# Two-layer sparse autoencoder: joint ReLU encoder, per-layer decoder, split-precision matmuls

A Trainium2 kernel in raw Bass, and a series of changes to it. Each change is traced through the code, then its result is given.

The batch of 512 is the moving dimension, and each matmul runs over chunks of 128 contraction rows: 16 chunks in each of four encoder passes and 32 in each of two decoder passes, with every pass filling the eight banks of `sums`. Sync loads weight chunks into the eight slots of `w_raw`. For each chunk the Scalar engine rounds the operands into `w_hi` and `v_hi`, the Vector engine subtracts to get `w_lo` and `v_lo` (four slots each), and the Tensor engine accumulates three products per bank. The semaphores `w_loaded`, `hi_done`, `lo_done` and `tile_multiplied` count chunks through these stages and free the slots again. After each pass the Scalar engine drains the banks with bias (and ReLU in the encoder), raising `bank_drained`, and Sync stores the decoder results from `out_sb`.

## The reference

~~~python
import numpy as np
import jax
import jax.numpy as jnp
def _softmax(x, axis=-1):
    return jax.nn.softmax(x, axis=axis)
def _gelu(x):
    return jax.nn.gelu(x, approximate=True)
def _silu(x):
    return jax.nn.silu(x)
def _sigmoid(x):
    return jax.nn.sigmoid(x)
def _layernorm(x, axis=-1, eps=1e-05):
    m = jnp.mean(x, axis=axis, keepdims=True)
    v = jnp.var(x, axis=axis, keepdims=True)
    return (x - m) / jnp.sqrt(v + eps)
def _scatter_add(tgt, idx, src, axis=0):
    return tgt.at[idx].add(src)
def _segment_sum(src, seg, n):
    return jax.ops.segment_sum(src, seg, n)
kernel_name = 'mk_rec_standalone_d1_rec_r8_7edb0b'
def setup_inputs(seed: int=0):
    np.random.seed(seed)
    _w = jnp.asarray
    def _rec_inputs():
        import jax
        import jax.numpy as jnp
        _rk = jax.random.key(seed)
        r_x = -0.000520686 + 1.00062 * jax.random.normal(jax.random.fold_in(_rk, 1), (512, 2, 1024), jnp.float32)
        return r_x
    r_x = _rec_inputs()
    def _L0_rec_setup():
        import jax, jax.numpy as jnp
        import numpy as np
        B, L, D, F = (1024, 2, 1024, 4096)
        key = jax.random.key(seed)
        k1, k2, k3 = jax.random.split(key, 3)
        scale = 1.0 / np.sqrt(D)
        x = jax.random.normal(k1, (B, L, D), dtype=jnp.float32)
        W_enc = jax.random.normal(k2, (L, D, F), dtype=jnp.float32) * scale
        b_enc = jnp.zeros((F,), dtype=jnp.float32)
        W_dec = jax.random.normal(k3, (L, F, D), dtype=jnp.float32) * scale
        b_dec = jnp.zeros((L, D), dtype=jnp.float32)
        return {'x': x, 'W_enc': W_enc, 'b_enc': b_enc, 'W_dec': W_dec, 'b_dec': b_dec}
    _L0_rec_all = _L0_rec_setup()
    _L0_rec_in = {k: v for k, v in _L0_rec_all.items() if k in ('W_enc', 'b_enc', 'W_dec', 'b_dec')}
    del _L0_rec_all
    return {'r_x': r_x, 'L0_rec_W_enc': _L0_rec_in['W_enc'], 'L0_rec_b_enc': _L0_rec_in['b_enc'], 'L0_rec_W_dec': _L0_rec_in['W_dec'], 'L0_rec_b_dec': _L0_rec_in['b_dec']}
def reference(r_x, L0_rec_W_enc, L0_rec_b_enc, L0_rec_W_dec, L0_rec_b_dec):
    import jax
    import jax.numpy as jnp
    def _L0_rec_ref(x, W_enc, b_enc, W_dec, b_dec):
        import jax, jax.numpy as jnp
        import numpy as np
        B, L, D, F = (1024, 2, 1024, 4096)
        f = jax.nn.relu(jnp.einsum('bld,ldf->bf', x, W_enc) + b_enc)
        x_hat = jnp.einsum('bf,lfd->bld', f, W_dec) + b_dec
        return x_hat
    y = _L0_rec_ref(r_x, L0_rec_W_enc, L0_rec_b_enc, L0_rec_W_dec, L0_rec_b_dec)
    return y
_drawn_inputs = setup_inputs
def setup_inputs(seed=0):
    import zlib
    import numpy as np
    out = dict(_drawn_inputs(seed))
    spreads = {'L0_rec_b_enc': (0.0, 0.1), 'L0_rec_b_dec': (0.0, 0.1)}
    factors = {}
    for name, (base, spread) in spreads.items():
        noise = np.random.default_rng([zlib.crc32(name.encode()), seed]).standard_normal(out[name].shape)
        drawn = base * np.exp(spread * noise) if base else spread * noise
        out[name] = jnp.asarray(drawn.astype(out[name].dtype))
    for name, factor in factors.items():
        out[name] = (out[name] * factor).astype(out[name].dtype)
    return out
~~~

## The kernel

This version passes the check below.

~~~python
from contextlib import ExitStack
import concourse.bass as bass
from concourse import mybir
def autoencoder_kernel(nc, xT, w_enc, b_enc, w_dec, b_dec, outT):
    F32 = mybir.dt.float32
    F32R = mybir.dt.float32r
    ACT = mybir.ActivationFunctionType
    ALU = mybir.AluOpType
    P = 128
    K, B = xT.shape
    LAYERS, F, D = w_dec.shape
    BANKS = 8
    W = BANKS * P
    ENC_K, DEC_K = K // P, F // P
    ENC_PASSES, DEC_PASSES = F // W, LAYERS * D // W
    assert D == W and B == 512
    ENC_CHUNKS = ENC_PASSES * ENC_K
    SPLIT = 4
    RAW = 8
    AHEAD = SPLIT - 1
    assert ENC_K % RAW == 0 and DEC_K % RAW == 0 and RAW % SPLIT == 0
    PIECES = 4
    PIECE = W // PIECES
    WARM = 8
    ENC_ROUNDS, DEC_ROUNDS = ENC_K // RAW, DEC_K // RAW
    DEC_FIRST = ENC_PASSES * ENC_ROUNDS
    w_enc = w_enc.rearrange("l d f -> (l d) f")
    with ExitStack() as ctx:
        def sbuf(name, shape, dt=F32):
            return ctx.enter_context(nc.sbuf_tensor(name, shape, dt))
        def sem(name):
            return ctx.enter_context(nc.semaphore(name))
        x_sb = sbuf("x_sb", [P, ENC_K, B])
        f_sb = sbuf("f_sb", [P, DEC_K, B])
        w_raw = sbuf("w_raw", [P, RAW, W])
        w_hi = sbuf("w_hi", [P, SPLIT, W], F32R)
        w_lo = sbuf("w_lo", [P, SPLIT, W], F32R)
        v_hi = sbuf("v_hi", [P, SPLIT, B], F32R)
        v_lo = sbuf("v_lo", [P, SPLIT, B], F32R)
        out_sb = sbuf("out_sb", [P, BANKS, B])
        zeros = sbuf("zeros", [P, B], mybir.dt.bfloat16)
        b_enc_sb = sbuf("b_enc_sb", [P, DEC_K])
        b_dec_sb = sbuf("b_dec_sb", [P, DEC_PASSES * BANKS])
        sums = ctx.enter_context(nc.psum_tensor("sums", [P, BANKS, B], F32))
        w_loaded = [sem(f"w_loaded{s}") for s in range(RAW)]
        x_loaded = [sem(f"x_loaded{j}") for j in range(ENC_K)]
        bias_loaded = sem("bias_loaded")
        piece_loaded = [sem(f"piece_loaded{q}") for q in range(PIECES - 1)]
        hi_begun = sem("hi_begun")
        lo_begun = sem("lo_begun")
        zeros_set = sem("zeros_set")
        hi_done = sem("hi_done")
        lo_done = sem("lo_done")
        tile_multiplied = sem("tile_multiplied")
        bank_drained = sem("bank_drained")
        stored = [sem(f"stored{m}") for m in range(BANKS)]
        block = ctx.enter_context(nc.Block())
        @block.sync
        def _(sp):
            def load_w(src, rounds, j):
                if type(rounds) is not int or rounds * RAW + j >= RAW:
                    sp.wait_ge(lo_done, rounds * RAW + (j - RAW + 1))
                sp.dma_start(w_raw[:, j % RAW, :], src).then_inc(w_loaded[j % RAW], 16)
            def store(h):
                for m in range(BANKS):
                    sp.wait_ge(bank_drained, (ENC_PASSES + h) * BANKS + m + 1)
                    row = (h * BANKS + m) * P
                    sp.dma_start(outT[row:row + P, :], out_sb[:, m, :]).then_inc(stored[m], 16)
            for j in range(ENC_K):
                sp.dma_start(x_sb[:, j, :], xT[j * P:(j + 1) * P, :]).then_inc(x_loaded[j], 16)
                if j > 0:
                    load_w(w_enc[j * P:(j + 1) * P, 0:W], 0, j)
                else:
                    for q in range(PIECES):
                        cols = slice(q * PIECE, (q + 1) * PIECE)
                        sp.dma_start(w_raw[:, 0, cols], w_enc[0:P, cols]).then_inc(
                            piece_loaded[q] if q < PIECES - 1 else w_loaded[0], 16)
            sp.dma_start(b_enc_sb[:], b_enc).then_inc(bias_loaded, 16)
            sp.dma_start(b_dec_sb[:], b_dec).then_inc(bias_loaded, 16)
            with sp.Fori(1, ENC_PASSES) as g:
                for j in range(ENC_K):
                    load_w(w_enc[j * P:(j + 1) * P, bass.ds(g * W, W)], g * ENC_ROUNDS, j)
            for h in range(DEC_PASSES):
                first = DEC_FIRST + h * DEC_ROUNDS
                for j in range(RAW):
                    load_w(w_dec[h, j * P:(j + 1) * P, :], first, j)
                if h > 0:
                    store(h - 1)
                with sp.Fori(1, DEC_ROUNDS) as r:
                    for j in range(RAW):
                        load_w(w_dec[h, bass.ds(r * (RAW * P) + j * P, P), :], r + first, j)
            store(DEC_PASSES - 1)
            for m in range(BANKS):
                sp.wait_ge(stored[m], DEC_PASSES * 16)
        @block.scalar
        def _(act):
            def hi(v, rounds, j):
                act.wait_ge(w_loaded[j % RAW], (rounds + (j // RAW + 1)) * 16)
                if type(rounds) is not int or rounds * RAW + j >= SPLIT:
                    act.wait_ge(tile_multiplied, rounds * (RAW * BANKS) + (j + 1 - SPLIT) * BANKS)
                nc.scalar.copy(v_hi[:, j % SPLIT, :], v)
                nc.scalar.copy(w_hi[:, j % SPLIT, :], w_raw[:, j % RAW, :]).then_inc(hi_done, 1)
            def hi_x(rounds, j):
                act.wait_ge(x_loaded[j], 16)
                hi(x_sb[:, j, :], rounds, j)
            def drain_encoder(g, rounds):
                act.wait_ge(bias_loaded, 32)
                for m in range(BANKS):
                    act.wait_ge(tile_multiplied, rounds * (RAW * BANKS) + (m + 1 - BANKS))
                    tile = g * BANKS + m
                    nc.scalar.activation(f_sb[:, bass.ds(tile, 1), :], sums[:, m:m + 1, :], ACT.Relu,
                                         bias=b_enc_sb[:, bass.ds(tile, 1)]).then_inc(bank_drained, 1)
            def drain_decoder(h):
                rounds = DEC_FIRST + (h + 1) * DEC_ROUNDS
                for m in range(BANKS):
                    act.wait_ge(tile_multiplied, rounds * (RAW * BANKS) + (m + 1 - BANKS))
                    if h > 0:
                        act.wait_ge(stored[m], h * 16)
                    tile = h * BANKS + m
                    nc.scalar.activation(out_sb[:, m, :], sums[:, m, :], ACT.Identity,
                                         bias=b_dec_sb[:, tile:tile + 1]).then_inc(bank_drained, 1)
            act.wait_ge(x_loaded[0], 16)
            nc.scalar.copy(v_hi[:, 0, :], x_sb[:, 0, :]).then_inc(hi_begun, 1)
            for q in range(PIECES):
                cols = slice(q * PIECE, (q + 1) * PIECE)
                act.wait_ge(piece_loaded[q] if q < PIECES - 1 else w_loaded[0], 16)
                nc.scalar.copy(w_hi[:, 0, cols], w_raw[:, 0, cols]).then_inc(
                    hi_begun if q < PIECES - 1 else hi_done, 1)
            for j in range(1, SPLIT):
                hi_x(0, j)
            with act.Fori(0, ENC_PASSES - 1) as g:
                for j in range(SPLIT, ENC_K):
                    hi_x(g * ENC_ROUNDS, j)
                for j in range(AHEAD):
                    hi_x((g + 1) * ENC_ROUNDS, j)
                drain_encoder(g, (g + 1) * ENC_ROUNDS)
                hi_x((g + 1) * ENC_ROUNDS, AHEAD)
            for j in range(SPLIT, ENC_K):
                hi_x((ENC_PASSES - 1) * ENC_ROUNDS, j)
            act.wait_ge(bank_drained, (ENC_PASSES - 1) * BANKS)
            for j in range(AHEAD):
                hi(f_sb[:, j, :], DEC_FIRST, j)
            drain_encoder(ENC_PASSES - 1, DEC_FIRST)
            act.wait_ge(bank_drained, ENC_PASSES * BANKS)
            for h in range(DEC_PASSES):
                first = DEC_FIRST + h * DEC_ROUNDS
                for j in range(AHEAD, RAW):
                    hi(f_sb[:, j, :], first, j)
                with act.Fori(1, DEC_ROUNDS) as r:
                    for j in range(RAW):
                        hi(f_sb[:, bass.ds(r * RAW + j, 1), :], r + first, j)
                if h + 1 < DEC_PASSES:
                    for j in range(AHEAD):
                        hi(f_sb[:, j, :], first + DEC_ROUNDS, j)
                drain_decoder(h)
        @block.vector
        def _(dve):
            def lo(v, rounds, j):
                dve.wait_ge(hi_done, rounds * RAW + (j + 1))
                nc.vector.tensor_tensor(v_lo[:, j % SPLIT, :], v, v_hi[:, j % SPLIT, :].bitcast(F32),
                                        ALU.subtract)
                nc.vector.tensor_tensor(w_lo[:, j % SPLIT, :], w_raw[:, j % RAW, :],
                                        w_hi[:, j % SPLIT, :].bitcast(F32),
                                        ALU.subtract).then_inc(lo_done, 1)
            nc.vector.memset(zeros[:], 0.0).then_inc(zeros_set, 1)
            dve.wait_ge(hi_begun, 1)
            nc.vector.tensor_tensor(v_lo[:, 0, :], x_sb[:, 0, :], v_hi[:, 0, :].bitcast(F32),
                                    ALU.subtract).then_inc(lo_begun, 1)
            for q in range(PIECES):
                cols = slice(q * PIECE, (q + 1) * PIECE)
                if q < PIECES - 1:
                    dve.wait_ge(hi_begun, q + 2)
                else:
                    dve.wait_ge(hi_done, 1)
                nc.vector.tensor_tensor(w_lo[:, 0, cols], w_raw[:, 0, cols], w_hi[:, 0, cols].bitcast(F32),
                                        ALU.subtract).then_inc(lo_begun if q < PIECES - 1 else lo_done, 1)
            for j in range(1, ENC_K):
                lo(x_sb[:, j, :], 0, j)
            with dve.Fori(1, ENC_PASSES) as g:
                for j in range(ENC_K):
                    lo(x_sb[:, j, :], g * ENC_ROUNDS, j)
            for h in range(DEC_PASSES):
                first = DEC_FIRST + h * DEC_ROUNDS
                with dve.Fori(0, DEC_ROUNDS) as r:
                    for j in range(RAW):
                        lo(f_sb[:, bass.ds(r * RAW + j, 1), :], r + first, j)
        @block.tensor
        def _(pe):
            def multiply(rounds, j, start=False, stop=False, drained=None):
                pe.wait_ge(hi_done, rounds * RAW + (j + 1))
                pe.wait_ge(lo_done, rounds * RAW + (j + 1))
                s = j % SPLIT
                for m in range(BANKS):
                    if drained is not None:
                        pe.wait_ge(bank_drained, drained + (m + 1))
                    cols = slice(m * P, (m + 1) * P)
                    out = sums[:, m, :]
                    nc.tensor.matmul(out, w_hi[:, s, cols], v_hi[:, s, :], start=start, stop=False)
                    nc.tensor.matmul(out, w_hi[:, s, cols], v_lo[:, s, :], start=False, stop=False)
                    nc.tensor.matmul(out, w_lo[:, s, cols], v_hi[:, s, :], start=False,
                                     stop=stop).then_inc(tile_multiplied, 1)
            pe.wait_ge(zeros_set, 1)
            for _ in range(WARM):
                nc.tensor.matmul(sums[:, BANKS - 1, :], zeros[:, 0:P], zeros[:], start=True, stop=True)
            for m in range(BANKS):
                q = m * P // PIECE
                if q < PIECES - 1:
                    pe.wait_ge(hi_begun, q + 2)
                else:
                    pe.wait_ge(hi_done, 1)
                cols = slice(m * P, (m + 1) * P)
                out = sums[:, m, :]
                nc.tensor.matmul(out, w_hi[:, 0, cols], v_hi[:, 0, :], start=True, stop=False)
                if m == 0:
                    pe.wait_ge(lo_begun, 1)
                nc.tensor.matmul(out, w_hi[:, 0, cols], v_lo[:, 0, :], start=False, stop=False)
                if q < PIECES - 1:
                    pe.wait_ge(lo_begun, q + 2)
                else:
                    pe.wait_ge(lo_done, 1)
                nc.tensor.matmul(out, w_lo[:, 0, cols], v_hi[:, 0, :], start=False,
                                 stop=False).then_inc(tile_multiplied, 1)
            with pe.Fori(0, ENC_PASSES) as g:
                for j in range(1, ENC_K):
                    multiply(g * ENC_ROUNDS, j, stop=j == ENC_K - 1)
                multiply((g + 1) * ENC_ROUNDS, 0, start=True, drained=g * BANKS)
            for h in range(DEC_PASSES):
                first = DEC_FIRST + h * DEC_ROUNDS
                if h > 0:
                    multiply(first, 0, start=True, drained=(ENC_PASSES + h - 1) * BANKS)
                for j in range(1, RAW):
                    multiply(first, j)
                with pe.Fori(1, DEC_ROUNDS - 1) as r:
                    for j in range(RAW):
                        multiply(r + first, j)
                for j in range(RAW):
                    multiply(first + DEC_ROUNDS - 1, j, stop=j == RAW - 1)
def kernel(r_x, L0_rec_W_enc, L0_rec_b_enc, L0_rec_W_dec, L0_rec_b_dec):
    import numpy as np
    import concourse.bacc as bacc
    from concourse.bass_utils import run_bass_kernel_spmd
    x, w_enc, b_enc, w_dec, b_dec = (np.asarray(a) for a in (
        r_x, L0_rec_W_enc, L0_rec_b_enc, L0_rec_W_dec, L0_rec_b_dec))
    batch, layers, width = x.shape
    arrays = {
        "xT": np.ascontiguousarray(x.reshape(batch, layers * width).T),
        "w_enc": np.ascontiguousarray(w_enc),
        "b_enc": np.ascontiguousarray(b_enc.reshape(-1, 128).T),
        "w_dec": np.ascontiguousarray(w_dec),
        "b_dec": np.ascontiguousarray(b_dec.reshape(-1, 128).T),
    }
    nc = bacc.Bacc("TRN2", target_bir_lowering=False, num_devices=1)
    args = [nc.dram_tensor(name, a.shape, mybir.dt.from_np(a.dtype), kind="ExternalInput").ap()
            for name, a in arrays.items()]
    out = nc.dram_tensor("outT", (layers * width, batch), mybir.dt.float32, kind="ExternalOutput").ap()
    autoencoder_kernel(nc, *args, out)
    result = run_bass_kernel_spmd(nc, [arrays], core_ids=[0])
    outT = result.results[0]["outT"]
    return np.ascontiguousarray(outT.T).reshape(batch, layers, width)
~~~

## The check

Each version is built for the chip and then run in the instruction-level simulator with its race detector on. The run must end, and the outputs must be finite and agree with the reference within bounds. A version can fail by a data race (a PSUM bank conflict among them), a semaphore race, a deadlock, NaN or inf, wrong values, a read of memory that it has not written, or a refusal by the build. The simulator fills memory that was never written with NaN and refuses most reads of bytes that still belong to an earlier tile.

## Change 1, to the kernel above

~~~diff
--- before.py
+++ after.py
@@ -14,7 +14,6 @@
     ENC_K, DEC_K = K // P, F // P
     ENC_PASSES, DEC_PASSES = F // W, LAYERS * D // W
     assert D == W and B == 512
-    ENC_CHUNKS = ENC_PASSES * ENC_K
     SPLIT = 4
     RAW = 8
     AHEAD = SPLIT - 1
@@ -47,6 +46,7 @@
         bias_loaded = sem("bias_loaded")
         piece_loaded = [sem(f"piece_loaded{q}") for q in range(PIECES - 1)]
         hi_begun = sem("hi_begun")
+        hi_helped = sem("hi_helped")
         lo_begun = sem("lo_begun")
         zeros_set = sem("zeros_set")
         hi_done = sem("hi_done")
@@ -120,8 +120,8 @@
                     nc.scalar.activation(out_sb[:, m, :], sums[:, m, :], ACT.Identity,
                                          bias=b_dec_sb[:, tile:tile + 1]).then_inc(bank_drained, 1)
             act.wait_ge(x_loaded[0], 16)
-            nc.scalar.copy(v_hi[:, 0, :], x_sb[:, 0, :]).then_inc(hi_begun, 1)
-            for q in range(PIECES):
+            nc.scalar.copy(v_hi[:, 0, 0:B // 2], x_sb[:, 0, 0:B // 2]).then_inc(hi_begun, 1)
+            for q in range(1, PIECES):
                 cols = slice(q * PIECE, (q + 1) * PIECE)
                 act.wait_ge(piece_loaded[q] if q < PIECES - 1 else w_loaded[0], 16)
                 nc.scalar.copy(w_hi[:, 0, cols], w_raw[:, 0, cols]).then_inc(
@@ -163,14 +163,19 @@
                                         w_hi[:, j % SPLIT, :].bitcast(F32),
                                         ALU.subtract).then_inc(lo_done, 1)
             nc.vector.memset(zeros[:], 0.0).then_inc(zeros_set, 1)
+            dve.wait_ge(piece_loaded[0], 16)
+            nc.vector.tensor_copy(w_hi[:, 0, 0:PIECE], w_raw[:, 0, 0:PIECE]).then_inc(hi_helped, 1)
+            dve.wait_ge(x_loaded[0], 16)
+            nc.vector.tensor_copy(v_hi[:, 0, B // 2:], x_sb[:, 0, B // 2:]).then_inc(hi_helped, 1)
             dve.wait_ge(hi_begun, 1)
+            dve.wait_ge(hi_helped, 2)
             nc.vector.tensor_tensor(v_lo[:, 0, :], x_sb[:, 0, :], v_hi[:, 0, :].bitcast(F32),
                                     ALU.subtract).then_inc(lo_begun, 1)
             for q in range(PIECES):
                 cols = slice(q * PIECE, (q + 1) * PIECE)
-                if q < PIECES - 1:
-                    dve.wait_ge(hi_begun, q + 2)
-                else:
+                if 0 < q < PIECES - 1:
+                    dve.wait_ge(hi_begun, q + 1)
+                elif q == PIECES - 1:
                     dve.wait_ge(hi_done, 1)
                 nc.vector.tensor_tensor(w_lo[:, 0, cols], w_raw[:, 0, cols], w_hi[:, 0, cols].bitcast(F32),
                                         ALU.subtract).then_inc(lo_begun if q < PIECES - 1 else lo_done, 1)
@@ -199,27 +204,7 @@
                     nc.tensor.matmul(out, w_hi[:, s, cols], v_lo[:, s, :], start=False, stop=False)
                     nc.tensor.matmul(out, w_lo[:, s, cols], v_hi[:, s, :], start=False,
                                      stop=stop).then_inc(tile_multiplied, 1)
-            pe.wait_ge(zeros_set, 1)
-            for _ in range(WARM):
-                nc.tensor.matmul(sums[:, BANKS - 1, :], zeros[:, 0:P], zeros[:], start=True, stop=True)
-            for m in range(BANKS):
-                q = m * P // PIECE
-                if q < PIECES - 1:
-                    pe.wait_ge(hi_begun, q + 2)
-                else:
-                    pe.wait_ge(hi_done, 1)
-                cols = slice(m * P, (m + 1) * P)
-                out = sums[:, m, :]
-                nc.tensor.matmul(out, w_hi[:, 0, cols], v_hi[:, 0, :], start=True, stop=False)
-                if m == 0:
-                    pe.wait_ge(lo_begun, 1)
-                nc.tensor.matmul(out, w_hi[:, 0, cols], v_lo[:, 0, :], start=False, stop=False)
-                if q < PIECES - 1:
-                    pe.wait_ge(lo_begun, q + 2)
-                else:
-                    pe.wait_ge(lo_done, 1)
-                nc.tensor.matmul(out, w_lo[:, 0, cols], v_hi[:, 0, :], start=False,
-                                 stop=False).then_inc(tile_multiplied, 1)
+            multiply(0, 0, start=True)
             with pe.Fori(0, ENC_PASSES) as g:
                 for j in range(1, ENC_K):
                     multiply(g * ENC_ROUNDS, j, stop=j == ENC_K - 1)
~~~

The Tensor engine's warm-up and piecewise first chunk become `multiply(0, 0, start=True)`, while the Vector engine copies the first quarter of `w_hi` and the right half of `v_hi` for that chunk. Two things are to be checked: whether the waits on `hi_done` and `lo_done` in `multiply` cover the parts counted by `hi_helped`, and whether the Vector engine's `hi_begun` thresholds match the remaining Scalar copies.

For chunk 0 the Scalar engine copies the left half of `v_hi` (`hi_begun` 1) and pieces 1, 2 and 3 of `w_hi` (`hi_begun` 2 and 3, then `hi_done` 1). The Vector engine copies piece 0 and the right half, raising `hi_helped` to 2, and passes `dve.wait_ge(hi_helped, 2)` before its first subtraction. `multiply` waits for `hi_done` 1 and `lo_done` 1. The piece-3 subtraction raises `lo_done`; it stands behind that wait and behind the other subtractions in a queue that the Trainium skill's page "PSUM — Partial Sum Buffer" calls strict FIFO. So `lo_done` covers the helped parts. Eight increments bring `tile_multiplied` to 8, which chunk 4 awaits before reusing slot 0.

The `v_lo` subtraction waits for `hi_begun` 1, the left half. Piece 0 needs only the Vector engine's own copy. Piece 1 waits for `hi_begun` 2, piece 2 for 3 and piece 3 for `hi_done` 1, each raised by the copy being read. Nothing reads `zeros` any more, and every bank opens with `start=True`.

Verdict: it passes the check.

Result: the version passed the check.

## Change 2, to the kernel above

~~~diff
--- before.py
+++ after.py
@@ -134,8 +134,7 @@
                 for j in range(AHEAD):
                     hi_x((g + 1) * ENC_ROUNDS, j)
                 drain_encoder(g, (g + 1) * ENC_ROUNDS)
-                hi_x((g + 1) * ENC_ROUNDS, AHEAD)
-            for j in range(SPLIT, ENC_K):
+            for j in range(AHEAD, ENC_K):
                 hi_x((ENC_PASSES - 1) * ENC_ROUNDS, j)
             act.wait_ge(bank_drained, (ENC_PASSES - 1) * BANKS)
             for j in range(AHEAD):
~~~

The Scalar engine's `hi_x` call for chunk `AHEAD` after `drain_encoder` is removed from the encoder loop, and the loop after it now starts at `AHEAD` instead of `SPLIT`. Two things are to be checked: whether every encoder pass has each of its `ENC_K` chunks split exactly once, and whether `hi_done` reaches each count that `lo` and `multiply` wait for with the matching chunk in the slot.

`ENC_PASSES` is 4, `ENC_K` 16 and `AHEAD` 3. Before the loop the Scalar engine splits chunks 0 to 3 of pass 0. Trips g = 0, 1, 2 split chunks 4 to 15 of pass g and chunks 0 to 2 of pass g + 1. The loop after them splits chunks 3 to 15 of pass 3. Chunk 3 of passes 1 and 2 is never split, so the encoder raises `hi_done` 62 times for 64 chunks. The decoder adds 64, and the total is 126.

`lo` and `multiply` still count 128 chunks. From chunk 3 of pass 1 on they are released by a later chunk's copy, and for that chunk they find chunk 15 of pass 0 in slot 3. That spoils sums, but values are compared only once the run ends.

The three chunks copied ahead of each earlier drain hide the shortage of two. In the last decoder pass, the Vector and Tensor engines need `hi_done` 127 for the next-to-last chunk. `tile_multiplied` stays at 126 × 8 = 1008. The Scalar engine has no copy left and waits in `drain_decoder(1)` for 1024 + 1 - 8 = 1017. Sync waits in `store` for `bank_drained` 41 at 40.

Verdict: it deadlocks.

Result: the version deadlocked.

~~~text
DeadlockException: Deadlock detected!
simulate(): machine quiescent with 5 timeline(s) still parked — deadlock:
  The program has branches, so an instruction said to be still to come may never run.
  Core 0: PE is stuck at I-3378 (EventSemaphore, just before kernel.py:197): hi_done (Sem131) is 126 and must be >= 127. Everything found on this core that adds to it has run; ACT I-1196 (TensorCopy, kernel.py:102) is the last in program order.
  Core 0: DVE is stuck at I-3529 (FusedRegOps, just before kernel.py:159): hi_done (Sem131) is 126 and must be >= 127. Everything found on this core that adds to it has run; ACT I-1196 (TensorCopy, kernel.py:102) is the last in program order.
[cut]
~~~

## Change 3, on top of change 1

~~~diff
--- before.py
+++ after.py
@@ -14,6 +14,7 @@
     ENC_K, DEC_K = K // P, F // P
     ENC_PASSES, DEC_PASSES = F // W, LAYERS * D // W
     assert D == W and B == 512
+    ENC_CHUNKS = ENC_PASSES * ENC_K
     SPLIT = 4
     RAW = 8
     AHEAD = SPLIT - 1
@@ -37,18 +38,12 @@
         v_hi = sbuf("v_hi", [P, SPLIT, B], F32R)
         v_lo = sbuf("v_lo", [P, SPLIT, B], F32R)
         out_sb = sbuf("out_sb", [P, BANKS, B])
-        zeros = sbuf("zeros", [P, B], mybir.dt.bfloat16)
         b_enc_sb = sbuf("b_enc_sb", [P, DEC_K])
         b_dec_sb = sbuf("b_dec_sb", [P, DEC_PASSES * BANKS])
         sums = ctx.enter_context(nc.psum_tensor("sums", [P, BANKS, B], F32))
         w_loaded = [sem(f"w_loaded{s}") for s in range(RAW)]
         x_loaded = [sem(f"x_loaded{j}") for j in range(ENC_K)]
         bias_loaded = sem("bias_loaded")
-        piece_loaded = [sem(f"piece_loaded{q}") for q in range(PIECES - 1)]
-        hi_begun = sem("hi_begun")
-        hi_helped = sem("hi_helped")
-        lo_begun = sem("lo_begun")
-        zeros_set = sem("zeros_set")
         hi_done = sem("hi_done")
         lo_done = sem("lo_done")
         tile_multiplied = sem("tile_multiplied")
@@ -68,13 +63,7 @@
                     sp.dma_start(outT[row:row + P, :], out_sb[:, m, :]).then_inc(stored[m], 16)
             for j in range(ENC_K):
                 sp.dma_start(x_sb[:, j, :], xT[j * P:(j + 1) * P, :]).then_inc(x_loaded[j], 16)
-                if j > 0:
-                    load_w(w_enc[j * P:(j + 1) * P, 0:W], 0, j)
-                else:
-                    for q in range(PIECES):
-                        cols = slice(q * PIECE, (q + 1) * PIECE)
-                        sp.dma_start(w_raw[:, 0, cols], w_enc[0:P, cols]).then_inc(
-                            piece_loaded[q] if q < PIECES - 1 else w_loaded[0], 16)
+                load_w(w_enc[j * P:(j + 1) * P, 0:W], 0, j)
             sp.dma_start(b_enc_sb[:], b_enc).then_inc(bias_loaded, 16)
             sp.dma_start(b_dec_sb[:], b_dec).then_inc(bias_loaded, 16)
             with sp.Fori(1, ENC_PASSES) as g:
@@ -119,23 +108,15 @@
                     tile = h * BANKS + m
                     nc.scalar.activation(out_sb[:, m, :], sums[:, m, :], ACT.Identity,
                                          bias=b_dec_sb[:, tile:tile + 1]).then_inc(bank_drained, 1)
-            act.wait_ge(x_loaded[0], 16)
-            nc.scalar.copy(v_hi[:, 0, 0:B // 2], x_sb[:, 0, 0:B // 2]).then_inc(hi_begun, 1)
-            for q in range(1, PIECES):
-                cols = slice(q * PIECE, (q + 1) * PIECE)
-                act.wait_ge(piece_loaded[q] if q < PIECES - 1 else w_loaded[0], 16)
-                nc.scalar.copy(w_hi[:, 0, cols], w_raw[:, 0, cols]).then_inc(
-                    hi_begun if q < PIECES - 1 else hi_done, 1)
-            for j in range(1, SPLIT):
+            for j in range(AHEAD):
                 hi_x(0, j)
             with act.Fori(0, ENC_PASSES - 1) as g:
-                for j in range(SPLIT, ENC_K):
+                for j in range(AHEAD, ENC_K):
                     hi_x(g * ENC_ROUNDS, j)
                 for j in range(AHEAD):
                     hi_x((g + 1) * ENC_ROUNDS, j)
                 drain_encoder(g, (g + 1) * ENC_ROUNDS)
-                hi_x((g + 1) * ENC_ROUNDS, AHEAD)
-            for j in range(SPLIT, ENC_K):
+            for j in range(AHEAD, ENC_K):
                 hi_x((ENC_PASSES - 1) * ENC_ROUNDS, j)
             act.wait_ge(bank_drained, (ENC_PASSES - 1) * BANKS)
             for j in range(AHEAD):
@@ -162,26 +143,7 @@
                 nc.vector.tensor_tensor(w_lo[:, j % SPLIT, :], w_raw[:, j % RAW, :],
                                         w_hi[:, j % SPLIT, :].bitcast(F32),
                                         ALU.subtract).then_inc(lo_done, 1)
-            nc.vector.memset(zeros[:], 0.0).then_inc(zeros_set, 1)
-            dve.wait_ge(piece_loaded[0], 16)
-            nc.vector.tensor_copy(w_hi[:, 0, 0:PIECE], w_raw[:, 0, 0:PIECE]).then_inc(hi_helped, 1)
-            dve.wait_ge(x_loaded[0], 16)
-            nc.vector.tensor_copy(v_hi[:, 0, B // 2:], x_sb[:, 0, B // 2:]).then_inc(hi_helped, 1)
-            dve.wait_ge(hi_begun, 1)
-            dve.wait_ge(hi_helped, 2)
-            nc.vector.tensor_tensor(v_lo[:, 0, :], x_sb[:, 0, :], v_hi[:, 0, :].bitcast(F32),
-                                    ALU.subtract).then_inc(lo_begun, 1)
-            for q in range(PIECES):
-                cols = slice(q * PIECE, (q + 1) * PIECE)
-                if 0 < q < PIECES - 1:
-                    dve.wait_ge(hi_begun, q + 1)
-                elif q == PIECES - 1:
-                    dve.wait_ge(hi_done, 1)
-                nc.vector.tensor_tensor(w_lo[:, 0, cols], w_raw[:, 0, cols], w_hi[:, 0, cols].bitcast(F32),
-                                        ALU.subtract).then_inc(lo_begun if q < PIECES - 1 else lo_done, 1)
-            for j in range(1, ENC_K):
-                lo(x_sb[:, j, :], 0, j)
-            with dve.Fori(1, ENC_PASSES) as g:
+            with dve.Fori(0, ENC_PASSES) as g:
                 for j in range(ENC_K):
                     lo(x_sb[:, j, :], g * ENC_ROUNDS, j)
             for h in range(DEC_PASSES):
~~~

The piecewise start is removed from the Sync, Scalar and Vector streams, so chunk 0 takes the ordinary path, and the Scalar encoder loops run from `AHEAD`. Two things are to be checked: whether the Scalar engine splits every chunk of every encoder pass exactly once, and whether the first chunk's load, split and `multiply` are ordered by `x_loaded`, `w_loaded`, `hi_done` and `lo_done` alone.

Before its loop the Scalar engine splits chunks 0 to 2 of pass 0. Each of three trips splits chunks 3 to 15 of pass g and 0 to 2 of pass g + 1, and the last loop splits 3 to 15 of pass 3: 3 + 3 × 16 + 13 = 64, each chunk once. Chunk 3 waits for `tile_multiplied` g × 128, which frees slot 3 from chunk 15 of the pass before; at g = 0 the threshold is 0. Ahead of each drain, `hi_done` reaches 16 × (g + 1) + 3, enough for the Tensor engine to finish pass g.

Chunk 0's loads raise `x_loaded[0]` and `w_loaded[0]` to 16, and `hi_x(0, 0)` waits for both. With 0 below `SPLIT` it needs no `tile_multiplied`. Its second copy raises `hi_done` to 1, `lo` waits for that and raises `lo_done` to 1, and `multiply` waits for both. The load of chunk 8 into slot 0 waits for `lo_done` 1 and raises `w_loaded[0]` to 32, as chunk 8's copy expects. The Vector loop now makes 4 × 16 `lo` calls, and no line still names a removed semaphore.

Verdict: it passes the check.

Result: the version passed the check.

## Change 4, to the kernel above

~~~diff
--- before.py
+++ after.py
@@ -14,7 +14,6 @@
     ENC_K, DEC_K = K // P, F // P
     ENC_PASSES, DEC_PASSES = F // W, LAYERS * D // W
     assert D == W and B == 512
-    ENC_CHUNKS = ENC_PASSES * ENC_K
     SPLIT = 4
     RAW = 8
     AHEAD = SPLIT - 1
@@ -47,6 +46,7 @@
         bias_loaded = sem("bias_loaded")
         piece_loaded = [sem(f"piece_loaded{q}") for q in range(PIECES - 1)]
         hi_begun = sem("hi_begun")
+        hi_helped = sem("hi_helped")
         lo_begun = sem("lo_begun")
         zeros_set = sem("zeros_set")
         hi_done = sem("hi_done")
@@ -120,8 +120,8 @@
                     nc.scalar.activation(out_sb[:, m, :], sums[:, m, :], ACT.Identity,
                                          bias=b_dec_sb[:, tile:tile + 1]).then_inc(bank_drained, 1)
             act.wait_ge(x_loaded[0], 16)
-            nc.scalar.copy(v_hi[:, 0, :], x_sb[:, 0, :]).then_inc(hi_begun, 1)
-            for q in range(PIECES):
+            nc.scalar.copy(v_hi[:, 0, 0:B // 2], x_sb[:, 0, 0:B // 2]).then_inc(hi_begun, 1)
+            for q in range(1, PIECES):
                 cols = slice(q * PIECE, (q + 1) * PIECE)
                 act.wait_ge(piece_loaded[q] if q < PIECES - 1 else w_loaded[0], 16)
                 nc.scalar.copy(w_hi[:, 0, cols], w_raw[:, 0, cols]).then_inc(
@@ -134,8 +134,7 @@
                 for j in range(AHEAD):
                     hi_x((g + 1) * ENC_ROUNDS, j)
                 drain_encoder(g, (g + 1) * ENC_ROUNDS)
-                hi_x((g + 1) * ENC_ROUNDS, AHEAD)
-            for j in range(SPLIT, ENC_K):
+            for j in range(AHEAD, ENC_K):
                 hi_x((ENC_PASSES - 1) * ENC_ROUNDS, j)
             act.wait_ge(bank_drained, (ENC_PASSES - 1) * BANKS)
             for j in range(AHEAD):
@@ -163,14 +162,19 @@
                                         w_hi[:, j % SPLIT, :].bitcast(F32),
                                         ALU.subtract).then_inc(lo_done, 1)
             nc.vector.memset(zeros[:], 0.0).then_inc(zeros_set, 1)
+            dve.wait_ge(piece_loaded[0], 16)
+            nc.vector.tensor_copy(w_hi[:, 0, 0:PIECE], w_raw[:, 0, 0:PIECE]).then_inc(hi_helped, 1)
+            dve.wait_ge(x_loaded[0], 16)
+            nc.vector.tensor_copy(v_hi[:, 0, B // 2:], x_sb[:, 0, B // 2:]).then_inc(hi_helped, 1)
             dve.wait_ge(hi_begun, 1)
+            dve.wait_ge(hi_helped, 2)
             nc.vector.tensor_tensor(v_lo[:, 0, :], x_sb[:, 0, :], v_hi[:, 0, :].bitcast(F32),
                                     ALU.subtract).then_inc(lo_begun, 1)
             for q in range(PIECES):
                 cols = slice(q * PIECE, (q + 1) * PIECE)
-                if q < PIECES - 1:
-                    dve.wait_ge(hi_begun, q + 2)
-                else:
+                if 0 < q < PIECES - 1:
+                    dve.wait_ge(hi_begun, q + 1)
+                elif q == PIECES - 1:
                     dve.wait_ge(hi_done, 1)
                 nc.vector.tensor_tensor(w_lo[:, 0, cols], w_raw[:, 0, cols], w_hi[:, 0, cols].bitcast(F32),
                                         ALU.subtract).then_inc(lo_begun if q < PIECES - 1 else lo_done, 1)
@@ -204,8 +208,10 @@
                 nc.tensor.matmul(sums[:, BANKS - 1, :], zeros[:, 0:P], zeros[:], start=True, stop=True)
             for m in range(BANKS):
                 q = m * P // PIECE
+                if m == 0:
+                    pe.wait_ge(hi_helped, 2)
                 if q < PIECES - 1:
-                    pe.wait_ge(hi_begun, q + 2)
+                    pe.wait_ge(hi_begun, q + 1)
                 else:
                     pe.wait_ge(hi_done, 1)
                 cols = slice(m * P, (m + 1) * P)
~~~

The Vector engine takes over part of the first chunk's `w_hi` and `v_hi` copies, signalled by `hi_helped`, and the Scalar encoder loop drops its trailing `hi_x` call while the following loop starts at `AHEAD`. Two things are to be checked: whether the `hi_helped` and `hi_begun` waits cover each part of the first chunk, and whether every encoder pass splits chunk `AHEAD` exactly once.

The Scalar engine raises `hi_begun` to 1 with the left half of `v_hi`, to 2 and 3 with pieces 1 and 2 of `w_hi`, and `hi_done` to 1 with piece 3. The Vector copies of piece 0 and the right half raise `hi_helped` to 2. Both readers wait for `hi_helped` 2 before reading slot 0, and for `hi_begun` 1, 2, 3 and `hi_done` 1 as the pieces need them. The first chunk is covered.

In the Scalar encoder loop, trip g runs `for j in range(SPLIT, ENC_K)` on pass g and `for j in range(AHEAD)` on pass g + 1. Chunk 3 of pass 0 comes from the prologue and chunk 3 of pass 3 from the final loop, but no call splits chunk 3 of passes 1 and 2. `hi_done` gets 62 increments in the encoder and 64 in the decoder, 126 in all.

For the next-to-last decoder chunk `lo` and `multiply` wait for `hi_done` 127. The Tensor engine has raised `tile_multiplied` to 126 × 8 = 1008. The Scalar engine, past its last copy, waits for 1017 in `drain_decoder(1)`, and Sync waits for `bank_drained` 41 at 40. Wrong slot contents in between matter only to a finished run.

Verdict: it deadlocks.

Result: the version deadlocked.

~~~text
DeadlockException: Deadlock detected!
simulate(): machine quiescent with 5 timeline(s) still parked — deadlock:
  The program has branches, so an instruction said to be still to come may never run.
  Core 0: DVE is stuck at I-3532 (FusedRegOps, just before kernel.py:159): hi_done (Sem132) is 126 and must be >= 127. Everything found on this core that adds to it has run; ACT I-1194 (TensorCopy, kernel.py:102) is the last in program order.
  Core 0: PE is stuck at I-3381 (EventSemaphore, just before kernel.py:202): hi_done (Sem132) is 126 and must be >= 127. Everything found on this core that adds to it has run; ACT I-1194 (TensorCopy, kernel.py:102) is the last in program order.
[cut]
~~~

## Change 5, to the kernel above

~~~diff
--- before.py
+++ after.py
@@ -14,14 +14,13 @@
     ENC_K, DEC_K = K // P, F // P
     ENC_PASSES, DEC_PASSES = F // W, LAYERS * D // W
     assert D == W and B == 512
-    ENC_CHUNKS = ENC_PASSES * ENC_K
     SPLIT = 4
     RAW = 8
     AHEAD = SPLIT - 1
     assert ENC_K % RAW == 0 and DEC_K % RAW == 0 and RAW % SPLIT == 0
     PIECES = 4
     PIECE = W // PIECES
-    WARM = 8
+    WARM = 7
     ENC_ROUNDS, DEC_ROUNDS = ENC_K // RAW, DEC_K // RAW
     DEC_FIRST = ENC_PASSES * ENC_ROUNDS
     w_enc = w_enc.rearrange("l d f -> (l d) f")
@@ -47,6 +46,7 @@
         bias_loaded = sem("bias_loaded")
         piece_loaded = [sem(f"piece_loaded{q}") for q in range(PIECES - 1)]
         hi_begun = sem("hi_begun")
+        hi_helped = sem("hi_helped")
         lo_begun = sem("lo_begun")
         zeros_set = sem("zeros_set")
         hi_done = sem("hi_done")
@@ -54,6 +54,8 @@
         tile_multiplied = sem("tile_multiplied")
         bank_drained = sem("bank_drained")
         stored = [sem(f"stored{m}") for m in range(BANKS)]
+        right_drained = sem("right_drained")
+        right_stored = sem("right_stored")
         block = ctx.enter_context(nc.Block())
         @block.sync
         def _(sp):
@@ -61,8 +63,8 @@
                 if type(rounds) is not int or rounds * RAW + j >= RAW:
                     sp.wait_ge(lo_done, rounds * RAW + (j - RAW + 1))
                 sp.dma_start(w_raw[:, j % RAW, :], src).then_inc(w_loaded[j % RAW], 16)
-            def store(h):
-                for m in range(BANKS):
+            def store(h, tiles=BANKS):
+                for m in range(tiles):
                     sp.wait_ge(bank_drained, (ENC_PASSES + h) * BANKS + m + 1)
                     row = (h * BANKS + m) * P
                     sp.dma_start(outT[row:row + P, :], out_sb[:, m, :]).then_inc(stored[m], 16)
@@ -89,7 +91,10 @@
                 with sp.Fori(1, DEC_ROUNDS) as r:
                     for j in range(RAW):
                         load_w(w_dec[h, bass.ds(r * (RAW * P) + j * P, P), :], r + first, j)
-            store(DEC_PASSES - 1)
+            store(DEC_PASSES - 1, BANKS - 1)
+            sp.wait_ge(bank_drained, (ENC_PASSES + DEC_PASSES) * BANKS)
+            sp.dma_start(outT[outT.shape[0] - P:, 0:B // 2], out_sb[:, BANKS - 1, 0:B // 2]).then_inc(
+                stored[BANKS - 1], 16)
             for m in range(BANKS):
                 sp.wait_ge(stored[m], DEC_PASSES * 16)
         @block.scalar
@@ -117,11 +122,12 @@
                     if h > 0:
                         act.wait_ge(stored[m], h * 16)
                     tile = h * BANKS + m
-                    nc.scalar.activation(out_sb[:, m, :], sums[:, m, :], ACT.Identity,
+                    cols = slice(0, B // 2 if tile == DEC_PASSES * BANKS - 1 else B)
+                    nc.scalar.activation(out_sb[:, m, cols], sums[:, m, cols], ACT.Identity,
                                          bias=b_dec_sb[:, tile:tile + 1]).then_inc(bank_drained, 1)
             act.wait_ge(x_loaded[0], 16)
-            nc.scalar.copy(v_hi[:, 0, :], x_sb[:, 0, :]).then_inc(hi_begun, 1)
-            for q in range(PIECES):
+            nc.scalar.copy(v_hi[:, 0, 0:B // 2], x_sb[:, 0, 0:B // 2]).then_inc(hi_begun, 1)
+            for q in range(1, PIECES):
                 cols = slice(q * PIECE, (q + 1) * PIECE)
                 act.wait_ge(piece_loaded[q] if q < PIECES - 1 else w_loaded[0], 16)
                 nc.scalar.copy(w_hi[:, 0, cols], w_raw[:, 0, cols]).then_inc(
@@ -153,6 +159,10 @@
                     for j in range(AHEAD):
                         hi(f_sb[:, j, :], first + DEC_ROUNDS, j)
                 drain_decoder(h)
+            act.wait_ge(right_drained, 1)
+            act.dma_start(outT[outT.shape[0] - P:, B // 2:], out_sb[:, BANKS - 1, B // 2:]).then_inc(
+                right_stored, 16)
+            act.wait_ge(right_stored, 16)
         @block.vector
         def _(dve):
             def lo(v, rounds, j):
@@ -163,14 +173,19 @@
                                         w_hi[:, j % SPLIT, :].bitcast(F32),
                                         ALU.subtract).then_inc(lo_done, 1)
             nc.vector.memset(zeros[:], 0.0).then_inc(zeros_set, 1)
+            dve.wait_ge(piece_loaded[0], 16)
+            nc.vector.tensor_copy(w_hi[:, 0, 0:PIECE], w_raw[:, 0, 0:PIECE]).then_inc(hi_helped, 1)
+            dve.wait_ge(x_loaded[0], 16)
+            nc.vector.tensor_copy(v_hi[:, 0, B // 2:], x_sb[:, 0, B // 2:]).then_inc(hi_helped, 1)
             dve.wait_ge(hi_begun, 1)
+            dve.wait_ge(hi_helped, 2)
             nc.vector.tensor_tensor(v_lo[:, 0, :], x_sb[:, 0, :], v_hi[:, 0, :].bitcast(F32),
                                     ALU.subtract).then_inc(lo_begun, 1)
             for q in range(PIECES):
                 cols = slice(q * PIECE, (q + 1) * PIECE)
-                if q < PIECES - 1:
-                    dve.wait_ge(hi_begun, q + 2)
-                else:
+                if 0 < q < PIECES - 1:
+                    dve.wait_ge(hi_begun, q + 1)
+                elif q == PIECES - 1:
                     dve.wait_ge(hi_done, 1)
                 nc.vector.tensor_tensor(w_lo[:, 0, cols], w_raw[:, 0, cols], w_hi[:, 0, cols].bitcast(F32),
                                         ALU.subtract).then_inc(lo_begun if q < PIECES - 1 else lo_done, 1)
@@ -184,10 +199,14 @@
                 with dve.Fori(0, DEC_ROUNDS) as r:
                     for j in range(RAW):
                         lo(f_sb[:, bass.ds(r * RAW + j, 1), :], r + first, j)
+            dve.wait_ge(tile_multiplied, (DEC_FIRST + DEC_PASSES * DEC_ROUNDS) * RAW * BANKS)
+            dve.wait_ge(stored[BANKS - 1], (DEC_PASSES - 1) * 16)
+            nc.vector.tensor_scalar(out_sb[:, BANKS - 1, B // 2:], sums[:, BANKS - 1, B // 2:],
+                                    b_dec_sb[:, DEC_PASSES * BANKS - 1:DEC_PASSES * BANKS], None,
+                                    ALU.add).then_inc(right_drained, 1)
         @block.tensor
         def _(pe):
             def multiply(rounds, j, start=False, stop=False, drained=None):
-                pe.wait_ge(hi_done, rounds * RAW + (j + 1))
                 pe.wait_ge(lo_done, rounds * RAW + (j + 1))
                 s = j % SPLIT
                 for m in range(BANKS):
@@ -204,8 +223,10 @@
                 nc.tensor.matmul(sums[:, BANKS - 1, :], zeros[:, 0:P], zeros[:], start=True, stop=True)
             for m in range(BANKS):
                 q = m * P // PIECE
+                if m == 0:
+                    pe.wait_ge(hi_helped, 2)
                 if q < PIECES - 1:
-                    pe.wait_ge(hi_begun, q + 2)
+                    pe.wait_ge(hi_begun, q + 1)
                 else:
                     pe.wait_ge(hi_done, 1)
                 cols = slice(m * P, (m + 1) * P)
~~~

The Vector engine shares the first chunk's copies and drains the right half of the last output tile, which the Scalar engine stores, and `multiply` waits on `lo_done` alone. Two things are to be checked: whether both engines may read bank `BANKS - 1` of `sums` with only the waits given, and whether `lo_done` orders each `multiply` after the copies into `w_hi` and `v_hi`.

For the last tile the Scalar engine reads `sums[:, 7, 0:256]` and the Vector engine `sums[:, 7, 256:512]`, both on 128 partitions. Bank 7 is 512 fp32 values, 2048 bytes, so the halves share one bank in all four quadrants. The Scalar wait at m = 7 is `tile_multiplied` 16 × 64 + 8 - 8 = 1024 and `stored[7]` 16. The Vector waits are `tile_multiplied` (8 + 2 × 4) × 64 = 1024 and `stored[BANKS - 1]` 16. One event releases both, and neither engine waits for the other: `bank_drained` goes to Sync, and `right_drained` is awaited only after `drain_decoder`.

The Trainium skill's page "PSUM — Partial Sum Buffer" says that two engines on one bank and quadrant at once collide, reads against reads and disjoint columns included, and that colliding reads mostly get wrong data. The two reads race on bank 7, and a run on the chip would be harmed.

`lo` waits for `hi_done` n before the subtraction that raises `lo_done` to n, and `hi_done` n stands on the later of the two Scalar copies. `lo_done` alone therefore orders `multiply` after `w_hi` and `v_hi`; this place holds.

Verdict: it fails with a data race.

Result: the version failed with a data race.

~~~text
PsumBankConflict: PSUM bank conflict (core 0): DVE READ(sums) and the earlier Activation READ(sums) both use PSUM bank 7, partitions 0-31, and nothing orders them: the earlier instruction is Activation instruction #306 and engine DVE is only synchronized with Activation instructions through #298. Two engines may not access one 2048-byte PSUM bank within the same 32-partition quadrant at the same time, reads included and whether or not their bytes overlap (here partitions 0-127 on Activation and 0-127 on DVE): the bank is one single-ported RAM per partition and the hardware does not arbitrate. On trn2 the NEFF runs to completion and NRT reports TRAINIUM_NC_ERROR_TYPE_PSUM_COLLISION (NRT_EXEC_COMPLETED_WITH_ERR, code 1004), a colliding read can return corrupted data and a colliding Activation or DVE write is mostly dropped; measured for every pairing of a PE write, an Activation read or write and a DVE read or write in one block, clean across quadrants and across banks. Order the two with a semaphore wait, or put them on different banks. (neuron-cc's scheduler fences such pairs, in a pass concourse does not run; Tile serializes the accesses to each PSUM bank.)
[cut]
~~~

## Change 6, to the kernel above

~~~diff
--- before.py
+++ after.py
@@ -14,7 +14,6 @@
     ENC_K, DEC_K = K // P, F // P
     ENC_PASSES, DEC_PASSES = F // W, LAYERS * D // W
     assert D == W and B == 512
-    ENC_CHUNKS = ENC_PASSES * ENC_K
     SPLIT = 4
     RAW = 8
     AHEAD = SPLIT - 1
@@ -47,6 +46,7 @@
         bias_loaded = sem("bias_loaded")
         piece_loaded = [sem(f"piece_loaded{q}") for q in range(PIECES - 1)]
         hi_begun = sem("hi_begun")
+        hi_helped = sem("hi_helped")
         lo_begun = sem("lo_begun")
         zeros_set = sem("zeros_set")
         hi_done = sem("hi_done")
@@ -120,8 +120,8 @@
                     nc.scalar.activation(out_sb[:, m, :], sums[:, m, :], ACT.Identity,
                                          bias=b_dec_sb[:, tile:tile + 1]).then_inc(bank_drained, 1)
             act.wait_ge(x_loaded[0], 16)
-            nc.scalar.copy(v_hi[:, 0, :], x_sb[:, 0, :]).then_inc(hi_begun, 1)
-            for q in range(PIECES):
+            nc.scalar.copy(v_hi[:, 0, 0:B // 2], x_sb[:, 0, 0:B // 2]).then_inc(hi_begun, 1)
+            for q in range(1, PIECES):
                 cols = slice(q * PIECE, (q + 1) * PIECE)
                 act.wait_ge(piece_loaded[q] if q < PIECES - 1 else w_loaded[0], 16)
                 nc.scalar.copy(w_hi[:, 0, cols], w_raw[:, 0, cols]).then_inc(
@@ -163,14 +163,19 @@
                                         w_hi[:, j % SPLIT, :].bitcast(F32),
                                         ALU.subtract).then_inc(lo_done, 1)
             nc.vector.memset(zeros[:], 0.0).then_inc(zeros_set, 1)
+            dve.wait_ge(piece_loaded[0], 16)
+            nc.vector.tensor_copy(w_hi[:, 0, 0:PIECE], w_raw[:, 0, 0:PIECE]).then_inc(hi_helped, 1)
+            dve.wait_ge(x_loaded[0], 16)
+            nc.vector.tensor_copy(v_hi[:, 0, B // 2:], x_sb[:, 0, B // 2:]).then_inc(hi_helped, 1)
             dve.wait_ge(hi_begun, 1)
+            dve.wait_ge(hi_helped, 2)
             nc.vector.tensor_tensor(v_lo[:, 0, :], x_sb[:, 0, :], v_hi[:, 0, :].bitcast(F32),
                                     ALU.subtract).then_inc(lo_begun, 1)
             for q in range(PIECES):
                 cols = slice(q * PIECE, (q + 1) * PIECE)
-                if q < PIECES - 1:
-                    dve.wait_ge(hi_begun, q + 2)
-                else:
+                if 0 < q < PIECES - 1:
+                    dve.wait_ge(hi_begun, q + 1)
+                elif q == PIECES - 1:
                     dve.wait_ge(hi_done, 1)
                 nc.vector.tensor_tensor(w_lo[:, 0, cols], w_raw[:, 0, cols], w_hi[:, 0, cols].bitcast(F32),
                                         ALU.subtract).then_inc(lo_begun if q < PIECES - 1 else lo_done, 1)
@@ -204,8 +209,10 @@
                 nc.tensor.matmul(sums[:, BANKS - 1, :], zeros[:, 0:P], zeros[:], start=True, stop=True)
             for m in range(BANKS):
                 q = m * P // PIECE
+                if m == 0:
+                    pe.wait_ge(hi_helped, 2)
                 if q < PIECES - 1:
-                    pe.wait_ge(hi_begun, q + 2)
+                    pe.wait_ge(hi_begun, q + 1)
                 else:
                     pe.wait_ge(hi_done, 1)
                 cols = slice(m * P, (m + 1) * P)
~~~

For the first chunk, the Vector engine now copies the first quarter of `w_hi` and the right half of `v_hi`, counted on `hi_helped`, and the `hi_begun` thresholds drop by one. Two things are to be checked: whether each `hi_begun` threshold names the Scalar copy its reader needs, and whether `hi_helped` orders the Vector engine's copies before every read of them on both engines.

The Scalar engine's first copy, the left half of `v_hi`, raises `hi_begun` to 1. Its loop now starts at piece 1, so pieces 1 and 2 of `w_hi` raise it to 2 and 3, and piece 3 raises `hi_done` to 1. On the Vector side the `v_lo` subtraction waits for 1, piece 1 for 2, piece 2 for 3 and piece 3 for `hi_done` 1. On the Tensor side `q + 1` gives 1, 2 and 3 for pieces 0, 1 and 2. Piece 0 needs only the left half from the Scalar engine, and every threshold names the copy that is read.

The Vector copies wait for `piece_loaded[0]` and `x_loaded[0]`, then raise `hi_helped` to 2. The Vector engine waits for that 2 before its first subtraction, so it does not read its own `w_hi` and `v_hi` writes early. The Tensor engine waits for 2 at m = 0, ahead of all eight banks' real matmuls. Slot 0 is overwritten by chunk 4 only after `tile_multiplied` 8, by which time the Tensor engine has passed `hi_helped` 2 and `lo_done` 1.

Verdict: it passes the check.

Result: the version passed the check.

## Change 7, on top of change 3

~~~diff
--- before.py
+++ after.py
@@ -19,9 +19,6 @@
     RAW = 8
     AHEAD = SPLIT - 1
     assert ENC_K % RAW == 0 and DEC_K % RAW == 0 and RAW % SPLIT == 0
-    PIECES = 4
-    PIECE = W // PIECES
-    WARM = 8
     ENC_ROUNDS, DEC_ROUNDS = ENC_K // RAW, DEC_K // RAW
     DEC_FIRST = ENC_PASSES * ENC_ROUNDS
     w_enc = w_enc.rearrange("l d f -> (l d) f")
@@ -116,7 +113,8 @@
                 for j in range(AHEAD):
                     hi_x((g + 1) * ENC_ROUNDS, j)
                 drain_encoder(g, (g + 1) * ENC_ROUNDS)
-            for j in range(AHEAD, ENC_K):
+                hi_x((g + 1) * ENC_ROUNDS, AHEAD)
+            for j in range(SPLIT, ENC_K):
                 hi_x((ENC_PASSES - 1) * ENC_ROUNDS, j)
             act.wait_ge(bank_drained, (ENC_PASSES - 1) * BANKS)
             for j in range(AHEAD):
~~~

Unused constants are removed, the Scalar encoder loop gains a `hi_x` call for chunk `AHEAD` after `drain_encoder`, and the following loop starts at `SPLIT`. Two things are to be checked: whether no remaining line uses `PIECES`, `PIECE` or `WARM`, and whether the Scalar engine splits each chunk of each encoder pass exactly once, so that `hi_done` counts chunks.

In the version it starts from, Sync loads chunk 0 through `load_w`, the Scalar prologue calls `hi_x(0, j)`, the Vector loop calls `lo` from chunk 0 and the Tensor engine calls `multiply(0, 0, start=True)`. None of them uses `PIECES`, `PIECE` or `WARM`, so their removal is safe.

Trip g of the Scalar loop opens with `for j in range(AHEAD, ENC_K)`, chunks 3 to 15 of pass g, and now closes with chunk 3 of pass g + 1. Trip 0 thus splits chunk 3 of pass 1, and trip 1 opens by splitting it again. Both calls write `v_hi[:, 3, :]`. The second waits for `x_loaded[3]` 16, `w_loaded[3]` 48 and `tile_multiplied` 2 × 64 + 0 = 128, the same counts as the first. The 128 covers pass 0, hence Scalar copies through its chunk 15. No wait puts the second write behind the first: a race on `v_hi`.

The pair writes equal values and would not by itself harm a run on the chip. The counts would: the repeat raises `hi_done` to 21, releasing `lo` for chunk 4 before that chunk is split. That increment sits on the later `w_hi` copy, so the `v_hi` race is met first.

Verdict: it fails with a data race.

Result: the version failed with a data race.

~~~text
RaceCondition: Single-core race (core 0)
WRITE(v_hi) without proper synchronization with prior op WRITE(v_hi) which is Activation instruction #47, but this WRITE is only synchronized with Activation instructions through #32.
Prior Instruction I-778 : ACT TensorCopy wait:S[tile_multiplied]>=R[Activation_tmp_627] out=[dt.float32r@v_hi_set+1536:[[2048, 128], [1, 512]]] in=[dt.float32@x_sb_set+1536:[[8192, 128], [1, 512]]] 
Current Instruction I-527 : ACT TensorCopy wait:S[tile_multiplied]>=R[Activation_tmp_524] out=[dt.float32r@v_hi_set+1536:[[2048, 128], [1, 512]]] in=[dt.float32@x_sb_set+1536:[[8192, 128], [1, 512]]] 
~~~
